# A change to a kernel

A Trainium2 kernel in Tile. Each change is traced through the code before it is run; then its result is given, and at the end why.

## The kernel

This version passes the check below. Parts that the changes do not touch are left out, as marked.

~~~python
from contextlib import ExitStack
from functools import partial
import concourse.bass as bass
import concourse.tile as tile
from concourse import mybir
from concourse.ap import dram_disjoint_views
from concourse.masks import make_identity
from concourse._compat import with_exitstack
F32 = mybir.dt.float32
I32 = mybir.dt.int32
BF16 = mybir.dt.bfloat16
U32 = mybir.dt.uint32
AF = mybir.ActivationFunctionType
ALU = mybir.AluOpType
AX = mybir.AxisListType
PSUM = bass.MemoryType.PSUM
P = 128
BIG = 3.0e38
LN_EPS = 1e-5
ATTN_EPS = 1.1920928955078125e-07
@with_exitstack
def macaron_kernel(
# ... lines 23 to 39 left out
):
    nc = tc.nc
    B, N, D = x.shape
    E = wexp.shape[1]
    WROW = wexp.shape[2]
    HD = 16
    H = D // HD
    NT = N // P
    NC = D // P
    NS = ws1.shape[1] // P
    TB = 512
    TPB = TB // P
    NB = N // TB
    NG = 4
    EPG = E // NG
    T = B * N
    K = 2
    RB = 256
    NR = RB // P
    CAP = T + P
    DR = D + 8
    SKIP = 1 << 24
    HT = TPB
    VL = 8
    N1 = ((T - N) * K - E * (RB - 1)) // RB // VL * VL
    N2 = -(-((K * T - E) // P + E - NR * N1) // VL) * VL
    NBLK = N1 + N2 // NR
    NBH = -(-max(N1, N2 + 1) // VL) * VL
    MB = T // P
    USUAL = (K * T) // RB + E // NR // 2 + 1
    GC = P // HT
    const = ctx.enter_context(tc.tile_pool(name="const", bufs=1))
    wp = ctx.enter_context(tc.tile_pool(name="weights", bufs=1))
    xpool = ctx.enter_context(tc.tile_pool(name="xres", bufs=4))
    big = ctx.enter_context(tc.tile_pool(name="big", bufs=3))
    mid = ctx.enter_context(tc.tile_pool(name="mid", bufs=3))
    rp = ctx.enter_context(tc.tile_pool(name="route", bufs=1))
    ps_h = ctx.enter_context(tc.tile_pool(name="ps_h", bufs=2, space=PSUM))
    ps_y = ctx.enter_context(tc.tile_pool(name="ps_y", bufs=2, space=PSUM))
    ps_m = ctx.enter_context(tc.tile_pool(name="ps_m", bufs=2, space=PSUM))
    x_v = x.rearrange("b (p j) d -> b p j d", p=P)
    out_v = out.rearrange("b (p j) d -> b p j d", p=P)
# ... lines 82 to 85 left out
    ys_v = ys_d.rearrange("(k b p j) d -> k b p j d", k=K, b=B, p=P)
    xk_d = [tc.dram_tile([P, NT, D], F32, name=f"xk_{b}") for b in range(B)]
    xt_d = [tc.dram_tile([NB, P, NC, TB], F32, name=f"xt_{b}") for b in range(B)]
    def load_x(b, src, pieces=1):
        xt = xpool.tile([P, NT, D], F32, tag="x", name=f"x_{b}")
        n = NT // pieces
        for i in range(pieces):
            nc.sync.dma_start(
                out=xt[:, i * n : (i + 1) * n, :], in_=src[:, i * n : (i + 1) * n, :]
            )
        return xt
    xs = {0: load_x(0, x_v[0], 4)}
    ws1_sb = wp.tile([P, NC, NS * P], F32, name="ws1_sb")
    ws3_sb = wp.tile([P, NC, NS * P], F32, name="ws3_sb")
    ws2_sb = wp.tile([P, NS, D], F32, name="ws2_sb")
    nc.sync.dma_start(out=ws1_sb[:], in_=ws1.rearrange("(c p) i -> p c i", p=P))
    nc.sync.dma_start(out=ws3_sb[:], in_=ws3.rearrange("(c p) i -> p c i", p=P))
    gwT = wp.tile([P, NC, GC], F32, name="gwT")
    nc.vector.memset(gwT[:], 0.0)
    nc.sync.dma_start(out=gwT[:, :, 0:E], in_=gate_wT.rearrange("(c p) e -> p c e", p=P))
    bc = const.tile([P, 2 * NS], F32, name="bc")
    nc.sync.dma_start(out=bc[:], in_=bcol)
    nc.sync.dma_start(out=ws2_sb[:], in_=ws2.rearrange("(s p) d -> p s d", p=P))
    xs[1] = load_x(1, x_v[1], 2)
    gb = const.tile([P, E], F32, name="gb")
    nc.sync.dma_start(out=gb[:], in_=gate_b.partition_broadcast(P))
    hb2 = const.tile([P, D], F32, name="hb2")
    nc.sync.dma_start(out=hb2[:], in_=bs2.partition_broadcast(P))
    nc.vector.tensor_scalar(hb2[:], hb2[:], 0.5, None, ALU.mult)
    bpj = const.tile([P, D], F32, name="bpj")
    nc.sync.dma_start(out=bpj[:], in_=b_proj.partition_broadcast(P))
    wall = wp.tile([P, E, WROW], F32, name="wall")
    wqk_sb = wp.tile([P, NC, 2 * D], F32, name="wqk_sb")
    wv_sb = wp.tile([P, NC, D], F32, name="wv_sb")
    wproj_sb = wp.tile([P, NC, D], F32, name="wproj_sb")
    def load_late_weights():
        for g in range(4):
            es = slice(g * E // 4, (g + 1) * E // 4)
            nc.sync.dma_start(out=wall[:, es, :], in_=wexp[:, es, :])
        nc.sync.dma_start(out=wqk_sb[:], in_=w_qkT.rearrange("(c p) f -> p c f", p=P))
        nc.sync.dma_start(out=wv_sb[:], in_=w_v.rearrange("(c p) f -> p c f", p=P))
        nc.sync.dma_start(out=wproj_sb[:], in_=w_projT.rearrange("(c p) f -> p c f", p=P))
    ident = const.tile([P, P], F32, name="ident")
    make_identity(nc, ident[:])
    eps_ln = const.tile([P, 1], F32, name="eps_ln")
    nc.gpsimd.memset(eps_ln[:], LN_EPS)
    early = rp.tile([P, 1], F32, tag="rstd", name="early", bufs=2)
    nc.scalar.activation(early[:], eps_ln[:], AF.Sqrt)
    def ramp(n, first, step, name):
        t = const.tile([P, n], F32, name=name)
        nc.gpsimd.iota(
            t[:], pattern=[[step, n]], base=first, channel_multiplier=0,
            allow_small_or_imprecise_dtypes=True,
        )
        return t
# ... lines 141 to 144 left out
    before = const.tile([P, NG, NG], F32, name="before")
# ... lines 146 to 150 left out
    headmask = const.tile([P, P // HD, HD], F32, name="headmask")
# ... lines 152 to 161 left out
    ones = const.tile([P, P], F32, name="ones")
    nc.gpsimd.memset(ones[:], 1.0)
    ones_c = const.tile([P, P], BF16, name="ones_c")
    nc.gpsimd.memset(ones_c[:], 1.0)
    nlow = const.tile([P, P], BF16, name="nlow")
# ... lines 167 to 169 left out
        base=0, channel_multiplier=1,
    )
    scanm = const.tile([P, E, NT], BF16, name="scanm")
    nc.gpsimd.memset(scanm[:], 1.0)
    nc.gpsimd.memset(scanm[:, :, 0:1], 0.0)
    def half(tag, shape, name, dtype=F32):
        bufs = {"xn": 8, "xnT": 6, "k": 2}[tag]
        return big.tile(shape, dtype, tag=tag, name=name, bufs=bufs)
    def layernorm(xt, name, res, width, parts=1):
        n = NT // parts
        for part in range(parts):
            mv = rp.tile([P, n, 2], F32, tag="mv", name=f"mv_{name}_{part}", bufs=2)
            for t in range(n):
                st = rp.tile([P, 6], F32, tag="st", name=f"st_{name}_{part}_{t}", bufs=4)
# ... lines 184 to 187 left out
            rstd = rp.tile([P, n], F32, tag="rstd", name=f"rstd_{name}_{part}", bufs=2)
            nc.scalar.activation(rstd[:], mv[:, :, 1], AF.Sqrt, bias=eps_ln[:])
            nc.vector.reciprocal(rstd[:], rstd[:])
            nmr = rp.tile([P, n], F32, tag="nmr", name=f"nmr_{name}_{part}", bufs=2)
# ... lines 192 to 204 left out
    def transposed(xns, name, res):
        for nb, xn in enumerate(xns):
            xnT = half("xnT", [P, NC, TB], f"xnT_{name}_{nb}")
            for c in range(NC):
                pt = ps_m.tile([P, TPB, P], F32, tag="m", name=f"pt_{name}_{nb}_{c}")
                for t in range(TPB):
                    nc.tensor.transpose(
                        pt[:, t, :], xn[:, t, c * P : (c + 1) * P], ident[:]
                    )
                nc.scalar.copy(xnT[:, c, :], pt.rearrange("p t n -> p (t n)"))
            res.append(xnT)
            yield
    def tile_of(halves, c, j):
        return halves[j // HT][:, c, (j % HT) * P : (j % HT + 1) * P]
    def pick_first_max(vals, n, name, oh):
        mx = rp.tile([P, NT], F32, tag="mx", name=f"mx_{name}")
# ... lines 221 to 231 left out
    def new_base(which):
        base = rp.tile([P, E], F32, tag="base", name=f"base_{which}", bufs=2)
        nc.gpsimd.tensor_copy(base[:], eoff[:])
        return base
    def route(base, which, b, xns, xnT, fine=False):
        name = f"{which}_{b}"
        pgT = ps_m.tile([P, NB, P], F32, tag="m", name=f"pgT_{name}")
        for nb in range(NB):
# ... lines 240 to 246 left out
        gT = mid.tile([P, NB, P], F32, tag="hb", name=f"gT_{name}", bufs=3)
        nc.scalar.copy(gT[:], pgT[:])
        yield
        pgs = ps_m.tile([P, NT, GC], F32, tag="m", name=f"pg_{name}")
        for nb in range(NB):
# ... lines 252 to 256 left out
        sm = rp.tile([P, NT], F32, tag="sm", name=f"sm_{name}")
        pr = rp.tile([P, NT, E], F32, tag="pr", name=f"pr_{name}")
# ... lines 259 to 269 left out
        sc = rp.tile([P, NT, E], F32, tag="sc", name=f"sc_{name}")
# ... lines 271 to 275 left out
        hi = rp.tile([P, npair], F32, tag="hi", name=f"hi_{name}")
        lo = rp.tile([P, npair], F32, tag="lo", name=f"lo_{name}")
# ... lines 278 to 281 left out
        gs = rp.tile([P, NT, NG], F32, tag="gs", name=f"gs_{name}")
        g2 = rp.tile([P, NT * NG], F32, tag="g2", name=f"g2_{name}")
        l2 = rp.tile([P, NT * NG], F32, tag="l2", name=f"l2_{name}")
# ... lines 285 to 291 left out
        cg = rp.tile([P, NT, NG, NG], F32, tag="cum", name=f"cg_{name}")
# ... lines 293 to 299 left out
        won = rp.tile([P, NT, NG], F32, tag="won", name=f"won_{name}")
        lost = rp.tile([P, NT, NG], F32, tag="lost", name=f"lost_{name}")
# ... lines 302 to 314 left out
        oh = rp.tile([P, NT, K, E], F32, tag="oh", name=f"oh_{name}")
        rest = rp.tile([P, NT, E], F32, tag="sel", name=f"rest_{name}")
# ... lines 317 to 320 left out
        sel = rp.tile([P, E, NT], BF16, tag="sel", name=f"sel_{name}")
        cum = rp.tile([P, E, NT], BF16, tag="cum", name=f"cum_{name}")
# ... lines 323 to 331 left out
        pr_ = ps_m.tile([P, E * NT + E], F32, tag="m", name=f"prk_{name}")
# ... lines 333 to 344 left out
        tmp2 = rp.tile([P, NT, K, E], F32, tag="tmp", name=f"tmpw_{name}")
# ... lines 346 to 348 left out
        cw = rp.tile([P, NT, K], F32, tag="cw", name=f"cw_{name}", bufs=2)
        nc.vector.tensor_reduce(cw[:], tmp2[:], axis=AX.X, op=ALU.add)
        rk = rp.tile([P, E, NT], F32, tag="sc", name=f"rk_{name}")
# ... lines 352 to 356 left out
        tmp = rp.tile([P, NT, K, E], F32, tag="tmp", name=f"tmp_{name}")
# ... lines 358 to 362 left out
        row = rp.tile([P, NT, K], F32, tag="row", name=f"row_{name}")
        nc.vector.tensor_reduce(row[:], tmp[:], axis=AX.X, op=ALU.add)
        rowi = rp.tile([P, NT, K], I32, tag="rowi", name=f"rowi_{name}", bufs=2)
# ... lines 366 to 393 left out
    def counts(base, name, unit):
        cnt = rp.tile([1, E], F32, tag="cnt", name=f"cnt_{name}", bufs=2)
        nc.vector.tensor_tensor(cnt[:], base[0:1, :], eoff[0:1, :], ALU.subtract)
        nc.vector.tensor_scalar(cnt[:], cnt[:], 1.0 / unit, None, ALU.mult)
        return cnt
    def whole(cnt, name, op):
        more = half("xn", [1, E, MB], f"more_{name}")
        nc.vector.tensor_tensor(
            more[:], cnt[:].unsqueeze(2).to_broadcast([1, E, MB]),
            iblk[0:1, 0:MB].unsqueeze(1).to_broadcast([1, E, MB]), op,
        )
        nblk = rp.tile([1, E], F32, tag="nb", name=f"nb_{name}")
        nc.vector.tensor_reduce(nblk[:], more[:], axis=AX.X, op=ALU.add)
        return nblk
    def listed(nblk, off, name, res, unit):
        end = rp.tile([1, E], F32, tag="end", name=f"end_{name}")
        nc.vector.tensor_tensor_scan(end[:], ones[0:1, 0:E], nblk[:], 0.0, ALU.mult, ALU.add)
        after = half("xn", [1, NBH, E], f"after_{name}", BF16)
# ... lines 412 to 420 left out
        if off is not None:
            step = rp.tile([1, E], F32, tag="step", name=f"step_{name}")
# ... lines 423 to 426 left out
        nc.vector.tensor_tensor(
            after[:], after[:], step[:].unsqueeze(1).to_broadcast([1, NBH, E]), ALU.mult
        )
        nc.vector.tensor_reduce(rv, after[:], axis=AX.X, op=ALU.add)
        yield
        nc.vector.tensor_scalar(ok, ev, float(E), float(unit), ALU.is_lt, ALU.mult)
        nc.vector.tensor_tensor(rv, iblk[0:1, :], rv, ALU.subtract)
        if off is not None:
            nc.vector.tensor_tensor(
                rv, rv, off[:, 0:1].to_broadcast([1, NBH]), ALU.add
            )
        nc.vector.tensor_tensor(rv, rv, ok, ALU.mult)
        nc.vector.scalar_tensor_tensor(rv, ev, float(CAP), rv, ALU.mult, ALU.add)
        if off is not None:
            nc.vector.tensor_copy(rv[:, N2 : N2 + 1], end[:, E - 1 : E])
        rmap = rp.tile([1, NBH], I32, tag="rmap", name=f"rmap_{name}", bufs=2)
        nc.vector.tensor_copy(rmap[:], rv)
        nc.vector.tensor_scalar(ev, ev, float(E - 1), None, ALU.min)
        emap = rp.tile([1, NBH], I32, tag="emap", name=f"emap_{name}", bufs=2)
        nc.vector.tensor_copy(emap[:], ev)
        res.append((emap, rmap))
        yield
    def first_map(base, which):
        name = f"{which}a"
        cnt = counts(base, name, RB)
        nc.vector.tensor_scalar(cnt[:], cnt[:], -1.0, None, ALU.add)
        nblk = whole(cnt, name, ALU.is_ge)
        maps = []
        for _ in listed(nblk, None, name, maps, RB):
            pass
        end = rp.tile([1, E], F32, tag="done", name=f"done_{name}", bufs=2)
        nc.vector.tensor_tensor_scan(end[:], ones[0:1, 0:E], nblk[:], 0.0, ALU.mult, ALU.add)
        nc.vector.tensor_tensor(end[:], end[:], nblk[:], ALU.subtract)
        nc.vector.tensor_scalar(end[:], end[:], -1.0, float(N1), ALU.mult, ALU.add)
        nc.vector.tensor_scalar(end[:], end[:], 0.0, None, ALU.max)
        nc.vector.tensor_tensor(end[:], end[:], nblk[:], ALU.min)
        nc.vector.tensor_scalar(end[:], end[:], float(NR), None, ALU.mult)
        fill = half("xn", [P, DR], f"fill_{which}")
        nc.gpsimd.memset(fill[:], 0.0)
        nc.gpsimd.memset(fill[:, D : D + 1], float(SKIP))
        return maps, end, fill
    def second_map(base, which, maps, done):
        name = f"{which}b"
        last = rp.tile([1, E], I32, tag="last", name=f"last_{which}")
        nc.vector.tensor_copy(last[:], base[0:1, :])
        nblk = whole(counts(base, name, P), name, ALU.is_gt)
        nc.vector.tensor_tensor(nblk[:], nblk[:], done[:], ALU.subtract)
        yield last
        yield from listed(nblk, done, name, maps, P)
    def fill_up(last, fill):
        v = xs_views[B * NT * K + E]
        nc.sync.dma_start(out=v[E * CAP : E * CAP + P, :], in_=fill[:])
        for e in range(E):
            if e % VL == 0:
                _, lv = nc.values_load_multi_w_load_instructions(
                    last[0:1, e : e + VL], engines=[mybir.EngineType.SP],
                    min_val=0, max_val=E * CAP - P,
                    skip_runtime_bounds_check_because="counts of rows are at most all tokens",
                )
            v = xs_views[B * NT * K + e]
            nc.sync.dma_start(out=v[bass.ds(lv[e % VL], P), :], in_=fill[:])
            if e % 2:
                yield
    def behind(routing, base, which, maps, done, fill):
        for _ in range(7):
            next(routing)
            yield
        other = second_map(base, which, maps, done)
        last = next(other)
        yield
        fills = fill_up(last, fill)
        live = True
        while live:
            live = False
            for g in (routing, routing, other, fills):
                if next(g, StopIteration) is not StopIteration:
                    live = True
                    yield
    def blocks(maps, which, steps, between):
        ENG = mybir.EngineType
        W2 = 2 * NC * P + 2
        evals, rvals = {}, {}
        xg, b2c, wc, at, xgT, hh = {}, {}, {}, {}, {}, {}
        def values(i):
            n, lst = (NR, 1) if i >= N1 else (1, 0)
            emap, rmap = maps[lst]
            o = (i - lst * N1) * n // VL * VL
            _, rl = nc.values_load_multi_w_load_instructions(
                rmap[0:1, o : o + VL], engines=[ENG.SP],
                min_val=0, max_val=E * CAP,
                skip_runtime_bounds_check_because="the lists hold such values only",
            )
            _, el = nc.values_load_multi_w_load_instructions(
                emap[0:1, o : o + VL], engines=[ENG.SP, ENG.DVE, ENG.PE] + [ENG.Activation] * lst,
                min_val=0, max_val=E - 1,
                skip_runtime_bounds_check_because="the lists hold such values only",
            )
            b0 = lst * N1 + o // n
            for k in range(VL // n):
                rvals[b0 + k] = rl[k * n : (k + 1) * n]
                evals[b0 + k] = el[k * n : (k + 1) * n]
        def begins(i):
            return i % VL == 0 if i < N1 else (i - N1) % (VL // NR) == 0
        def rows(i):
            xg[i] = mid.tile([P, NR, DR], F32, tag="u1", name=f"xg_{which}_{i}", bufs=4)
            if i < N1:
                src = xs_views[B * NT * K + E + 1] if i else xs_d
                nc.sync.dma_start(
                    out=xg[i][:],
                    in_=src[bass.ds(rvals[i][0], RB), :].rearrange("(p s) d -> p s d", s=NR),
                )
                return
            for s in range(NR):
                nc.sync.dma_start(
                    out=xg[i][:, s, :], in_=xs_d[bass.ds(rvals[i][s], P), :]
                )
        def bias(i):
            if i < N1:
                b2c[i] = mid.tile([P, 1, D], F32, tag="b2c", name=f"b2c_{which}_{i}", bufs=4)
            else:
                b2c[i] = half("xn", [P, NR, D], f"b2c_{which}_{i}")
            for s, e in enumerate(evals[i]):
                nc.sync.dma_start(
                    out=b2c[i][:, s, :], in_=be2[bass.ds(e, 1), :].to_broadcast([P, D])
                )
        def weights(i):
            if i < N1:
                wc[i] = big.tile([P, 1, W2], F32, tag="wc", name=f"wc_{which}_{i}", bufs=3)
            else:
                wc[i] = half("xn", [P, NR, W2], f"wc_{which}_{i}")
            for s, e in enumerate(evals[i]):
                copy = nc.scalar.copy if s else nc.vector.tensor_copy
                copy(wc[i][:, s : s + 1, :], wall[:, bass.ds(e, 1), 0:W2])
        def transpose(i):
            pt = ps_m.tile([P, NC, RB], F32, tag="m", name=f"pxg_{which}_{i}")
            for s in range(NR):
                for c in range(NC):
                    nc.tensor.transpose(
                        pt[:, c, s * P : (s + 1) * P], xg[i][:, s, c * P : (c + 1) * P],
                        ident[:],
                    )
            xgT[i] = mid.tile([P, NC, RB], F32, tag="u2", name=f"xgT_{which}_{i}", bufs=3)
            nc.scalar.copy(xgT[i][:], pt[:])
            at[i] = mid.tile([P, NR, 2], F32, tag="at", name=f"at_{which}_{i}", bufs=6)
            nc.vector.tensor_copy(at[i][:, :, 0:1].bitcast(I32), xg[i][:, :, D : D + 1])
            nc.vector.tensor_copy(at[i][:, :, 1:2], xg[i][:, :, D + 1 : D + 2])
            xg.pop(i)
        def first(i):
            p1 = ps_h.tile([P, RB], F32, tag="p1", name=f"q1_{which}_{i}")
            p3 = ps_h.tile([P, RB], F32, tag="p3", name=f"q3_{which}_{i}")
            w, t = wc.pop(i), xgT.pop(i)
            n = RB // len(evals[i])
            parts = [(s, slice(s * n, (s + 1) * n)) for s in range(RB // n)]
            for pt_, o in ((p1, 0), (p3, NC * P)):
                for s, cs in parts:
                    for c in range(NC):
                        nc.tensor.matmul(
                            pt_[:, cs], w[:, s, o + c * P : o + (c + 1) * P], t[:, c, cs],
                            start=(c == 0), stop=(c == NC - 1),
                        )
            h = mid.tile([P, RB], F32, tag="hb", name=f"hb_{which}_{i}", bufs=3)
            for s, cs in parts:
                nc.scalar.activation(h[:, cs], p1[:, cs], AF.Silu, bias=w[:, s, W2 - 2 : W2 - 1])
                nc.vector.scalar_tensor_tensor(
                    h[:, cs], p3[:, cs], w[:, s, W2 - 1 : W2], h[:, cs], ALU.add, ALU.mult
                )
            hh[i] = h
        def second(i):
            py = ps_y.tile([P, NR, D], F32, tag="y", name=f"qy_{which}_{i}")
            yo = mid.tile([P, NR, D], F32, tag="u3", name=f"yo_{which}_{i}", bufs=4)
            h, a, b2 = hh.pop(i), at.pop(i), b2c.pop(i)
            w2s = [wall[:, bass.ds(e, 1), W2 : W2 + D] for e in evals[i]]
            for s in range(NR):
                nc.tensor.matmul(
                    py[:, s : s + 1, :], h[:, s * P : (s + 1) * P], w2s[s % len(w2s)],
                    start=True, stop=True,
                )
            for s in range(NR):
                nc.scalar.activation(
                    yo[:, s, :], py[:, s, :], AF.Copy, scale=a[:, s, 1:2]
                )
                nc.vector.scalar_tensor_tensor(
                    yo[:, s, :], b2[:, s % b2.shape[1], :], a[:, s, 1:2], yo[:, s, :],
                    ALU.mult, ALU.add,
                )
                nc.gpsimd.indirect_dma_start(
                    out=ys_views[i * NR + s][:, :],
                    out_offset=bass.IndirectOffsetOnAxis(
                        ap=a[:, s, 0:1].bitcast(I32), axis=0
                    ),
                    in_=yo[:, s, :], in_offset=None,
                    bounds_check=K * T - 1, oob_is_err=False,
                )
        AHEAD = 4
        BIAS = 1
        BEHIND = 2
        def pipeline(lo, hi):
            if not begins(lo):
                values(lo)
            for i in range(lo, min(lo + AHEAD, hi)):
                if begins(i):
                    values(i)
                rows(i)
                if i < lo + BIAS:
                    bias(i)
            weights(lo)
            weights(lo + 1)
            transpose(lo)
            for i in range(lo, hi + BEHIND):
                n = i + AHEAD
                if n < hi:
                    if begins(n):
                        values(n)
                    rows(n)
                if i + BIAS < hi:
                    bias(i + BIAS)
                if i + 2 < hi:
                    weights(i + 2)
                if i + 1 < hi:
                    transpose(i + 1)
                if i < hi:
                    first(i)
                if i >= lo + BEHIND:
                    second(i - BEHIND)
                if lo == 0 and i <= hi:
                    next(steps, None)
                    for act in between.get(i, ()):
                        act()
        with tc.manual_schedule():
            pipeline(0, USUAL)
            _, (mv,) = nc.values_load_multi_w_load_instructions(
                maps[1][1][0:1, N2 : N2 + 1],
                engines=[ENG.SP, ENG.DVE, ENG.PE, ENG.Activation, ENG.Pool],
                min_val=0, max_val=N2,
                skip_runtime_bounds_check_because="there are at most so many half blocks",
            )
            with tc.If(mv > (USUAL - N1) * NR):
                pipeline(USUAL, NBLK)
    def shared_units(xt, xnT, name):
        for nb in range(NB):
            nc.vector.tensor_tensor(
                xt[:, nb * HT : (nb + 1) * HT, :], xt[:, nb * HT : (nb + 1) * HT, :],
                hb2[:].unsqueeze(1).to_broadcast([P, HT, D]), ALU.add,
            )
            hs = []
            for s in range(NS):
                p1 = ps_h.tile([P, TB], F32, tag="p1", name=f"p1_{name}_{nb}_{s}")
                p3 = ps_h.tile([P, TB], F32, tag="p3", name=f"p3_{name}_{nb}_{s}")
                for pt, w in ((p1, ws1_sb), (p3, ws3_sb)):
                    for c in range(NC):
                        nc.tensor.matmul(
                            pt[:], w[:, c, s * P : (s + 1) * P], xnT[nb][:, c, :],
                            start=(c == 0), stop=(c == NC - 1),
                        )
                h = mid.tile([P, TB], F32, tag="u2", name=f"hs_{name}_{nb}_{s}", bufs=3)
                nc.scalar.activation(h[:], p1[:], AF.Silu, bias=bc[:, s : s + 1])
                nc.vector.scalar_tensor_tensor(
                    h[:], p3[:], bc[:, NS + s : NS + s + 1], h[:], ALU.add, ALU.mult
                )
                hs.append(h)
                yield
            for t0 in range(0, TPB, 2):
                py = ps_y.tile([P, 2, D], F32, tag="y", name=f"py_{name}_{nb}_{t0}")
                for t in (t0, t0 + 1):
                    for s in range(NS):
                        nc.tensor.matmul(
                            py[:, t - t0, :], hs[s][:, t * P : (t + 1) * P], ws2_sb[:, s, :],
                            start=(s == 0), stop=(s == NS - 1),
                        )
                j = nb * TPB + t0
                nc.vector.scalar_tensor_tensor(
                    xt[:, j : j + 2, :], py[:], 0.5, xt[:, j : j + 2, :], ALU.mult, ALU.add
                )
                yield
    def combine(which, b, xt):
        for j in range(0, NT, 2):
            for k in range(K):
                y = mid.tile([P, 2, D], F32, tag="u1", name=f"y_{which}_{b}_{j}_{k}", bufs=4)
                nc.sync.dma_start(out=y[:], in_=ys_v[k, b, :, j : j + 2, :])
                nc.vector.tensor_tensor(
                    xt[:, j : j + 2, :], xt[:, j : j + 2, :], y[:], ALU.add
                )
            yield
    def attention(b, xt, axn, axnT):
        kh, qh = [], []
        ks = mid.tile([P, NB, D], F32, tag="u3", name=f"ks_{b}", bufs=4)
        pgs = [
            ps_h.tile([P, D], F32, tag="p3", name=f"pgs_{b}_{c}") for c in range(NC)
        ]
        nc.vector.tensor_tensor(
            xt[:], xt[:], bpj[:].unsqueeze(1).to_broadcast([P, NT, D]), ALU.add
        )
        for j in range(NT):
            nb, t = divmod(j, HT)
            if t == 0:
                kh.append(half("k", [P, HT, D], f"k_{b}_{nb}"))
                qh.append(half("xn", [P, HT, D], f"q_{b}_{nb}"))
            pk = ps_h.tile([P, 2, D], F32, tag="p1", name=f"pk_{b}_{j}")
            for c in range(NC):
                nc.tensor.matmul(
                    pk.rearrange("p k d -> p (k d)"), tile_of(axnT, c, j), wqk_sb[:, c, :],
                    start=(c == 0), stop=(c == NC - 1),
# ... lines 729 to 731 left out
            for c in range(NC):
                nc.tensor.matmul(
                    pgs[c][:], axn[nb][:, t, c * P : (c + 1) * P], kh[nb][:, t, :],
                    start=(j == 0), stop=(j == NT - 1),
                )
            if t == HT - 1:
                nc.vector.tensor_reduce(
                    ks[:, nb, :], kh[nb].rearrange("p j d -> p d j"), axis=AX.X, op=ALU.add
                )
            yield
        pks = ps_y.tile([P, D], F32, tag="y", name=f"pks_{b}")
        for nb in range(NB):
            nc.tensor.matmul(
                pks[:], ones[:], ks[:, nb, :], start=(nb == 0), stop=(nb == NB - 1)
            )
        ksb = mid.tile([P, D], F32, tag="b2c", name=f"ksb_{b}", bufs=4)
        nc.scalar.copy(ksb[:], pks[:])
        gs = big.tile([P, NC, D], F32, tag="wc", name=f"gsum_{b}", bufs=3)
# ... lines 750 to 753 left out
        for nb in range(NB):
            den = rp.tile([P, HT, H], F32, tag="den", name=f"den_{b}_{nb}", bufs=1)
            qk = half("k", [P, HT, D], f"qk_{b}_{nb}")
            nc.vector.tensor_tensor(
                qk[:], qh[nb][:], ksb[:].unsqueeze(1).to_broadcast([P, HT, D]), ALU.mult
            )
            nc.vector.tensor_reduce(
                den[:], qk.rearrange("p j (h d) -> p j h d", d=HD), axis=AX.X, op=ALU.add
            )
            nc.vector.tensor_scalar(den[:], den[:], ATTN_EPS, None, ALU.add)
            nc.vector.reciprocal(den[:], den[:])
            qv = qh[nb].rearrange("p j (h d) -> p j h d", d=HD)
            nc.vector.tensor_tensor(
                qv, qv, den[:].unsqueeze(3).to_broadcast([P, HT, H, HD]), ALU.mult
            )
            yield
        cm = mid.tile([P, NC, P], F32, tag="hb", name=f"cm_{b}", bufs=3)
        for c2 in range(NC):
            pcx = ps_h.tile([P, P], F32, tag="p3", name=f"pcx_{b}_{c2}")
            for c in range(NC):
                nc.tensor.matmul(
                    pcx[:], wv_sb[:, c, c2 * P : (c2 + 1) * P],
                    gs[:, c, c2 * P : (c2 + 1) * P], start=(c == 0), stop=(c == NC - 1),
                )
            nc.vector.tensor_tensor(cm[:, c2, :], pcx[:], mask2d, ALU.mult)
        mm = big.tile([P, NC, D], F32, tag="wc", name=f"mm_{b}", bufs=3)
        for c2 in range(NC):
            pm = ps_y.tile([P, D], F32, tag="y", name=f"pm_{b}_{c2}")
            nc.tensor.matmul(pm[:], cm[:, c2, :], wproj_sb[:, c2, :], start=True, stop=True)
            nc.scalar.copy(mm[:, c2, :], pm[:])
        yield
        yield from transposed(qh, f"q{b}", qT)
        for j in range(0, NT, 2):
            pp = ps_y.tile([P, 2, D], F32, tag="y", name=f"pp_{b}_{j}")
            for t in range(2):
                for c in range(NC):
                    nc.tensor.matmul(
                        pp[:, t, :], tile_of(qT, c, j + t), mm[:, c, :],
                        start=(c == 0), stop=(c == NC - 1),
                    )
            nc.vector.tensor_tensor(xt[:, j : j + 2, :], pp[:], xt[:, j : j + 2, :], ALU.add)
            yield
    def part(gen, n):
        for _ in range(n):
            next(gen, None)
            yield
    def run(*gens):
        live = [g for g in gens if g is not None]
        while live:
            for g in list(live):
                if next(g, StopIteration) is StopIteration:
                    live.remove(g)
    xns, xnTs = {}, {}
    def normed(which, b):
        xns[b], xnTs[b] = [], []
        parts = NT // 2 if (which, b) == (0, 0) else 1
        yield from layernorm(xs[b], f"f{which}_{b}", xns[b], DR, parts)
        yield from transposed(xns[b], f"f{which}_{b}", xnTs[b])
    LATE = 3
    base = new_base(0)
    for r in range(B + 1):
        if r == 1:
            load_late_weights()
        if 2 <= r + 1 < B:
            xs[r + 1] = load_x(r + 1, x_v[r + 1])
        s = r - 2
        routing = None
        if r >= 1:
            routing = route(base, 0, r - 1, xns.pop(r - 1), xnTs[r - 1], r == B)
        if r == B:
            maps, done, fill = first_map(base, 0)
            steps = behind(routing, base, 0, maps, done, fill)
        if r == B - 1:
            run(routing)
        run(
            normed(0, r) if r < B else None,
            routing if r < B else part(routing, 2),
            shared_units(xs[s], xnTs.pop(s), f"s0_{s}") if s >= 0 else None,
        )
        if 0 <= s < B - LATE:
            nc.sync.dma_start(out=xk_d[s][:], in_=xs.pop(s)[:])
    tc.no_sync_barrier()
    def park(b, j):
        nc.sync.dma_start(out=xk_d[b][:, j : j + 1, :], in_=xs[b][:, j : j + 1, :])
    def fetch(b, j):
        if j == 0:
            xs[b] = xpool.tile([P, NT, D], F32, tag="x", name=f"xf_{b}")
        nc.sync.dma_start(out=xs[b][:, j : j + 1, :], in_=xk_d[b][:, j : j + 1, :])
    def by_block(acts):
        res = {}
        for i, a in enumerate(acts):
            res.setdefault(N1 + i * (USUAL - N1) // len(acts), []).append(a)
        return res
    moves = [partial(fetch, 0, j) for j in range(NT)]
    for b in range(B - LATE, B - 1):
        moves += [partial(park, b, j) for j in range(NT)]
    moves += [partial(fetch, 1, j) for j in range(NT)]
    blocks(maps, 0, steps, by_block(moves))
    for b in range(B - LATE, B - 1):
        xs.pop(b)
    s = B - 1
    late = shared_units(xs[s], xnTs.pop(s), f"s0_{s}")
    base = new_base(1)
    axns, last = {}, []
    def begin(b):
        yield from combine(0, b, xs[b])
        axns[b] = ([], [])
        yield from layernorm(xs[b], f"a{b}", axns[b][0], D)
        yield from transposed(axns[b][0], f"a{b}", axns[b][1])
    def finish(b):
        yield from normed(1, b)
        if b < B - LATE:
            nc.sync.dma_start(out=xk_d[b][:], in_=xs.pop(b)[:])
            for nb in range(NB):
                nc.sync.dma_start(out=xt_d[b][nb], in_=xnTs[b][nb][:])
        if b == B - 1:
            last.extend(first_map(base, 1))
        routing = route(base, 1, b, xns.pop(b), xnTs[b], b == B - 1)
        if b == B - 1:
            last.append(routing)
            routing = part(routing, 2)
        yield from routing
    for r in range(B + 2):
        if 2 <= r + 1 < B - 1:
            xs[r + 1] = load_x(r + 1, xk_d[r + 1])
        s = r - 3
        run(
            finish(r - 2) if r >= 2 else None,
            attention(r - 1, xs[r - 1], *axns.pop(r - 1)) if 1 <= r <= B else None,
            begin(r) if r < B else None,
            late if r == 0 else None,
            shared_units(xs[s], xnTs.pop(s), f"s1_{s}") if s >= B - LATE else None,
        )
        if r == 0:
            nc.sync.dma_start(out=xk_d[B - 1][:], in_=xs.pop(B - 1)[:])
        if r == B - 2:
            xs[B - 1] = load_x(B - 1, xk_d[B - 1])
    s = B - 1
    run(shared_units(xs[s], xnTs.pop(s), f"s1_{s}"))
    tc.no_sync_barrier()
    def reload(b):
        xs[b] = load_x(b, xk_d[b])
        xnTs[b] = []
        for nb in range(NB):
            xnT = half("xnT", [P, NC, TB], f"xnTr_{b}_{nb}")
            nc.sync.dma_start(out=xnT[:], in_=xt_d[b][nb])
            xnTs[b].append(xnT)
    def reload_part(b, nb, c):
        if (nb, c) == (0, 0):
            xnTs[b] = []
        if c == 0:
            xnTs[b].append(half("xnT", [P, NC, TB], f"xnTr_{b}_{nb}"))
        nc.sync.dma_start(out=xnTs[b][nb][:, c, :], in_=xt_d[b][nb][:, c, :])
    moves = [partial(fetch, 0, j) for j in range(NT)]
    moves += [partial(reload_part, 0, nb, c) for nb in range(NB) for c in range(NC)]
    maps, done, fill, routing = last
    blocks(maps, 1, behind(routing, base, 1, maps, done, fill), by_block(moves))
    late = list(range(B - LATE, B))
    for b in range(B - LATE):
        if b + 1 < B - LATE:
            reload(b + 1)
        run(
            shared_units(xs[b], xnTs.pop(b), f"s1_{b}"),
            combine(1, late[0], xs[late[0]]) if late else None,
            combine(1, b, xs[b]),
        )
        for o in (late.pop(0), b) if late else (b,):
            nc.sync.dma_start(out=out_v[o], in_=xs.pop(o)[:])
_SHAPE = (8, 1024, 256)
def kernel(**inputs):
    import numpy as _np
    import concourse.bacc as _bacc
    from concourse.bass_utils import run_bass_kernel_spmd as _run
    a = {k: _np.asarray(v) for k, v in inputs.items()}
    f = lambda n: a["L0_ffn_" + n]
    E, NS = f("be1").shape[0], f("bs1").shape[0] // P
    D = f("We1").shape[1]
    by_chunk = lambda w: w.reshape(E, D // P, P, P).transpose(2, 0, 1, 3).reshape(P, E, -1)
    wexp = _np.concatenate(
        [
            by_chunk(f("We1")), by_chunk(f("We3")),
            f("be1").T[:, :, None], f("be3").T[:, :, None],
            f("We2").transpose(1, 0, 2),
        ],
        axis=2,
    )
    bcol = _np.concatenate([f("bs1").reshape(NS, P).T, f("bs3").reshape(NS, P).T], axis=1)
    w_qkv = a["L0_attn_w_qkv"]
    given = {
        "x": a["L0_attn_x"],
        "w_qkT": w_qkv[: 2 * D].T,
        "w_v": w_qkv[2 * D :].T,
        "w_projT": a["L0_attn_w_proj"].T,
        "b_proj": a["L0_attn_b_proj"],
        "gate_wT": f("gate_w").T,
        "gate_b": f("gate_b"),
        "wexp": wexp,
        "be2": f("be2"),
        "ws1": f("ws1"),
        "ws2": f("ws2"),
        "ws3": f("ws3"),
        "bs2": f("bs2"),
        "bcol": bcol,
    }
    nc = _bacc.Bacc("TRN2", target_bir_lowering=False, num_devices=1)
    arrays, args = {}, []
    for name, v in given.items():
        v = _np.ascontiguousarray(v)
        arrays[f"in_{name}_dram"] = v
        args.append(
            nc.dram_tensor(
                f"in_{name}_dram", v.shape, mybir.dt.from_np(v.dtype), kind="ExternalInput"
            ).ap()
        )
    args.append(nc.dram_tensor("out_0_dram", _SHAPE, F32, kind="ExternalOutput").ap())
    with tile.TileContext(nc) as tc:
        macaron_kernel(tc, *args)
    r = _run(nc, [arrays], core_ids=[0])
    return r.results[0]["out_0_dram"]
~~~

## The check

Each version is built for the chip and then run in the instruction-level simulator with its race detector on. The run must end, and the outputs must be finite and agree with the reference within bounds. A version can fail by a data race, a semaphore race, a deadlock, NaN or inf, wrong values, a read of memory that it has not written, or a refusal by the build. The simulator fills memory that was never written with NaN and refuses most reads of bytes that still belong to an earlier tile. Tile gives a tile its slot at its first write; tiles of one tag take their slots in the order in which the code first writes them, while other ready work may be reordered; a deadlock over slots is found when the kernel is built.

## Change 1, to the kernel above

~~~diff
--- before.py
+++ after.py
@@ -502,7 +502,7 @@
                 if next(g, StopIteration) is not StopIteration:
                     live = True
                     yield
-    def blocks(maps, which, steps, between):
+    def blocks(maps, which, steps, between, tail):
         ENG = mybir.EngineType
         W2 = 2 * NC * P + 2
         evals, rvals = {}, {}
@@ -660,44 +660,61 @@
                 min_val=0, max_val=N2,
                 skip_runtime_bounds_check_because="there are at most so many half blocks",
             )
+            tail()
             with tc.If(mv > (USUAL - N1) * NR):
                 pipeline(USUAL, NBLK)
-    def shared_units(xt, xnT, name):
+    def hidden(xnT, s, h, name):
+        p1 = ps_h.tile([P, TB], F32, tag="p1", name=f"p1_{name}_{s}")
+        p3 = ps_h.tile([P, TB], F32, tag="p3", name=f"p3_{name}_{s}")
+        for pt, w in ((p1, ws1_sb), (p3, ws3_sb)):
+            for c in range(NC):
+                nc.tensor.matmul(
+                    pt[:], w[:, c, s * P : (s + 1) * P], xnT[:, c, :],
+                    start=(c == 0), stop=(c == NC - 1),
+                )
+        nc.scalar.activation(h[:], p1[:], AF.Silu, bias=bc[:, s : s + 1])
+        nc.vector.scalar_tensor_tensor(
+            h[:], p3[:], bc[:, NS + s : NS + s + 1], h[:], ALU.add, ALU.mult
+        )
+    def add_bias(xh):
+        nc.vector.tensor_tensor(
+            xh, xh, hb2[:].unsqueeze(1).to_broadcast([P, HT, D]), ALU.add
+        )
+    def outputs(xh, hs, name):
+        for t0 in range(0, TPB, 2):
+            py = ps_y.tile([P, 2, D], F32, tag="y", name=f"py_{name}_{t0}")
+            for t in (t0, t0 + 1):
+                for s in range(NS):
+                    nc.tensor.matmul(
+                        py[:, t - t0, :], hs[s][:, t * P : (t + 1) * P], ws2_sb[:, s, :],
+                        start=(s == 0), stop=(s == NS - 1),
+                    )
+            nc.vector.scalar_tensor_tensor(
+                xh[:, t0 : t0 + 2, :], py[:], 0.5, xh[:, t0 : t0 + 2, :], ALU.mult, ALU.add
+            )
+            yield
+    def spare(name):
+        return big.tile([P, TB], F32, tag="wc", name=name, bufs=3)
+    def half_of(xt, nb):
+        return xt[:, nb * HT : (nb + 1) * HT, :]
+    def shared_units(xt, xnT, name, late_bias=False):
         for nb in range(NB):
-            nc.vector.tensor_tensor(
-                xt[:, nb * HT : (nb + 1) * HT, :], xt[:, nb * HT : (nb + 1) * HT, :],
-                hb2[:].unsqueeze(1).to_broadcast([P, HT, D]), ALU.add,
-            )
+            xh = half_of(xt, nb)
+            if not late_bias:
+                add_bias(xh)
             hs = []
             for s in range(NS):
-                p1 = ps_h.tile([P, TB], F32, tag="p1", name=f"p1_{name}_{nb}_{s}")
-                p3 = ps_h.tile([P, TB], F32, tag="p3", name=f"p3_{name}_{nb}_{s}")
-                for pt, w in ((p1, ws1_sb), (p3, ws3_sb)):
-                    for c in range(NC):
-                        nc.tensor.matmul(
-                            pt[:], w[:, c, s * P : (s + 1) * P], xnT[nb][:, c, :],
-                            start=(c == 0), stop=(c == NC - 1),
-                        )
-                h = mid.tile([P, TB], F32, tag="u2", name=f"hs_{name}_{nb}_{s}", bufs=3)
-                nc.scalar.activation(h[:], p1[:], AF.Silu, bias=bc[:, s : s + 1])
-                nc.vector.scalar_tensor_tensor(
-                    h[:], p3[:], bc[:, NS + s : NS + s + 1], h[:], ALU.add, ALU.mult
-                )
-                hs.append(h)
+                if late_bias and nb == 0:
+                    hs.append(spare(f"hs_{name}_{nb}_{s}"))
+                else:
+                    hs.append(
+                        mid.tile([P, TB], F32, tag="u2", name=f"hs_{name}_{nb}_{s}", bufs=3)
+                    )
+                hidden(xnT[nb], s, hs[s], f"{name}_{nb}")
                 yield
-            for t0 in range(0, TPB, 2):
-                py = ps_y.tile([P, 2, D], F32, tag="y", name=f"py_{name}_{nb}_{t0}")
-                for t in (t0, t0 + 1):
-                    for s in range(NS):
-                        nc.tensor.matmul(
-                            py[:, t - t0, :], hs[s][:, t * P : (t + 1) * P], ws2_sb[:, s, :],
-                            start=(s == 0), stop=(s == NS - 1),
-                        )
-                j = nb * TPB + t0
-                nc.vector.scalar_tensor_tensor(
-                    xt[:, j : j + 2, :], py[:], 0.5, xt[:, j : j + 2, :], ALU.mult, ALU.add
-                )
-                yield
+            if late_bias:
+                add_bias(xh)
+            yield from outputs(xh, hs, f"{name}_{nb}")
     def combine(which, b, xt):
         for j in range(0, NT, 2):
             for k in range(K):
@@ -842,17 +859,22 @@
     def by_block(acts):
         res = {}
         for i, a in enumerate(acts):
-            res.setdefault(N1 + i * (USUAL - N1) // len(acts), []).append(a)
+            res.setdefault(VL + i * (USUAL - 2 * VL) // len(acts), []).append(a)
         return res
+    def steps_of(gen, n):
+        for _ in range(n):
+            next(gen)
     moves = [partial(fetch, 0, j) for j in range(NT)]
     for b in range(B - LATE, B - 1):
         moves += [partial(park, b, j) for j in range(NT)]
-    moves += [partial(fetch, 1, j) for j in range(NT)]
-    blocks(maps, 0, steps, by_block(moves))
+    for b in range(1, LATE):
+        moves += [partial(fetch, b, j) for j in range(NT)]
+    s = B - 1
+    late = shared_units(xs[s], xnTs.pop(s), f"s0_{s}", True)
+    blocks(maps, 0, steps, by_block(moves), partial(steps_of, late, NS))
     for b in range(B - LATE, B - 1):
         xs.pop(b)
-    s = B - 1
-    late = shared_units(xs[s], xnTs.pop(s), f"s0_{s}")
+    tc.no_sync_barrier()
     base = new_base(1)
     axns, last = {}, []
     def begin(b):
@@ -874,14 +896,14 @@
             routing = part(routing, 2)
         yield from routing
     for r in range(B + 2):
-        if 2 <= r + 1 < B - 1:
+        if LATE <= r + 1 < B - 1:
             xs[r + 1] = load_x(r + 1, xk_d[r + 1])
         s = r - 3
         run(
+            late if r == 0 else None,
             finish(r - 2) if r >= 2 else None,
             attention(r - 1, xs[r - 1], *axns.pop(r - 1)) if 1 <= r <= B else None,
             begin(r) if r < B else None,
-            late if r == 0 else None,
             shared_units(xs[s], xnTs.pop(s), f"s1_{s}") if s >= B - LATE else None,
         )
         if r == 0:
@@ -891,34 +913,105 @@
     s = B - 1
     run(shared_units(xs[s], xnTs.pop(s), f"s1_{s}"))
     tc.no_sync_barrier()
-    def reload(b):
-        xs[b] = load_x(b, xk_d[b])
+    own = [(b, nb) for b in range(B - LATE) for nb in range(NB)]
+    NH = len(own)
+    AT_HAND = 3
+    xh, hs, left, todo = {}, {}, {}, list(range(2, B - LATE))
+    for b in range(B - LATE):
         xnTs[b] = []
-        for nb in range(NB):
-            xnT = half("xnT", [P, NC, TB], f"xnTr_{b}_{nb}")
-            nc.sync.dma_start(out=xnT[:], in_=xt_d[b][nb])
-            xnTs[b].append(xnT)
     def reload_part(b, nb, c):
-        if (nb, c) == (0, 0):
-            xnTs[b] = []
         if c == 0:
             xnTs[b].append(half("xnT", [P, NC, TB], f"xnTr_{b}_{nb}"))
         nc.sync.dma_start(out=xnTs[b][nb][:, c, :], in_=xt_d[b][nb][:, c, :])
+    def fetch_half(b, nb, t):
+        if t == 0:
+            xh[b, nb] = half("k", [P, HT, D], f"xf_{b}_{nb}")
+        j = nb * HT + t
+        nc.sync.dma_start(out=xh[b, nb][:, t : t + 1, :], in_=xk_d[b][:, j : j + 1, :])
+    def halves(b):
+        for nb in range(NB):
+            xh[b, nb] = half_of(xs[b], nb)
+    def first(h, s):
+        if s == 0:
+            hs[h] = []
+        b, nb = own[h]
+        name = f"hs_s1_{h}_{s}"
+        hs[h].append(mid.tile([P, TB], F32, tag="u1", name=name, bufs=4) if h else spare(name))
+        hidden(xnTs[b][nb], s, hs[h][s], f"s1_{h}")
+    def first_half():
+        for s in range(NS):
+            first(0, s)
     moves = [partial(fetch, 0, j) for j in range(NT)]
-    moves += [partial(reload_part, 0, nb, c) for nb in range(NB) for c in range(NC)]
+    moves += [partial(fetch_half, 1, nb, t) for nb in range(NB) for t in range(HT)]
+    moves += [
+        partial(reload_part, b, nb, c)
+        for b in range(AT_HAND) for nb in range(NB) for c in range(NC)
+    ]
     maps, done, fill, routing = last
-    blocks(maps, 1, behind(routing, base, 1, maps, done, fill), by_block(moves))
-    late = list(range(B - LATE, B))
-    for b in range(B - LATE):
-        if b + 1 < B - LATE:
-            reload(b + 1)
-        run(
-            shared_units(xs[b], xnTs.pop(b), f"s1_{b}"),
-            combine(1, late[0], xs[late[0]]) if late else None,
-            combine(1, b, xs[b]),
-        )
-        for o in (late.pop(0), b) if late else (b,):
-            nc.sync.dma_start(out=out_v[o], in_=xs.pop(o)[:])
+    blocks(
+        maps, 1, behind(routing, base, 1, maps, done, fill), by_block(moves), first_half
+    )
+    waiting = [(b, nb) for b in range(B - LATE, B) for nb in range(NB)]
+    order, rest = [], list(own)
+    while waiting or rest:
+        order += waiting[:1] + rest[:1]
+        waiting, rest = waiting[1:], rest[1:]
+    ys = {}
+    def load_ys(u):
+        b, nb = order[u]
+        for k in range(K):
+            ys[u, k] = half("xn", [P, HT, D], f"y_1_{u}_{k}")
+            nc.sync.dma_start(
+                out=ys[u, k][:], in_=ys_v[k, b, :, nb * HT : (nb + 1) * HT, :]
+            )
+    def store(key, what):
+        left[key].discard(what)
+        if left[key]:
+            return
+        b, nb = key
+        if key != own[-1]:
+            nc.gpsimd.dma_start(out=half_of(out_v[b], nb), in_=xh[key][:])
+        if b >= B - LATE and nb == NB - 1 and todo:
+            n = todo.pop(0)
+            xs[n] = load_x(n, xk_d[n])
+            halves(n)
+    def add_ys(u):
+        x_ = xh[order[u]]
+        for k in range(K):
+            nc.vector.tensor_tensor(x_[:], x_[:], ys.pop((u, k))[:], ALU.add)
+        if u + 4 < len(order):
+            load_ys(u + 4)
+        store(order[u], "y")
+    with tc.manual_schedule():
+        for b in [0] + list(range(B - LATE, B)):
+            halves(b)
+        left.update({key: {"y"} if key[0] >= B - LATE else {"y", "s"} for key in order})
+        for u in range(4):
+            load_ys(u)
+        u = 0
+        for h in range(NH):
+            adds = [] if h == 0 else [u] if h == 1 else [u, u + 1]
+            adds = [a for a in adds if a < len(order)]
+            u += len(adds)
+            for s in range(max(NS, len(adds))):
+                if h + 1 < NH and s < NS:
+                    first(h + 1, s)
+                for a in adds[s : s + 1]:
+                    add_ys(a)
+            b, nb = own[h]
+            if nb == NB - 1 and b + AT_HAND < B - LATE:
+                for i in range(NB):
+                    for c in range(NC):
+                        reload_part(b + AT_HAND, i, c)
+            add_bias(xh[b, nb][:])
+            for i, _ in enumerate(outputs(xh[b, nb], hs.pop(h), f"s1_{h}")):
+                if h == NH - 1:
+                    js = slice(nb * HT + 2 * i, nb * HT + 2 * i + 2)
+                    nc.sync.dma_start(
+                        out=out_v[b][:, js, :], in_=xh[b, nb][:, 2 * i : 2 * i + 2, :]
+                    )
+            store(own[h], "s")
+        assert u == len(order) and not any(left.values())
 _SHAPE = (8, 1024, 256)
 def kernel(**inputs):
     import numpy as _np
~~~

### Trace

1. Inventory.
 - `blocks` gains `tail()`, called between `pipeline(0, USUAL)` plus the load of `mv`, and `tc.If`.
 - `shared_units` is split into `hidden` (p1, p3), `add_bias`, `outputs` (ps_y) and `spare` (tag "wc", bufs 3); `late_bias` moves the bias add behind the hidden part.
 - `by_block` starts at VL instead of N1. Phase 0 also fetches batch 2, and `late` is created before `blocks`.
 - A `no_sync_barrier` is added, the loader starts at `LATE <= r + 1`, and `late` comes first in `run`.
 - The end is rewritten: halves of batch 1 in tag "k", six xnT tiles, hidden tiles in "u1", ys tiles in "xn", Pool stores, all in a manual schedule.

2. Constants. B=8, N=1024, D=256 give T=8192, NT=8, NB=2, HT=4, NC=2. E is not printed as a number; E=16 fits the layout: N1=(14336-4080)//256=40, N2=64, NBLK=72, USUAL=64+4+1=69. NS is not printed either. "u2" with 3 buffers suggests 2; step 8 returns to it.

3. Does the earlier start of the moves break slots of tag "x" (4) in phase 0? Live tiles are x_5, x_6 and x_7; x_0 to x_4 were stored. The 40 moves sit at 8 + i*53//40, that is blocks 8 to 59, all inside `range(0, 69)`. `fetch(0, 0)` takes the slot of x_4. Moves 8 to 23 park 5 and 6, and only then do fetches 1 and 2 need those slots. `shared_units` of 5 and 6 ended at r=7 and r=8, so the parked values are complete. The parks precede the fetches on SP, and slot release waits on their completion. No move depends on a step of `behind`.

4. Is the loader loop still consistent? After phase 0 the tiles are 0, 1, 2 and 7. At r=0 `late` finishes and x_7 is stored and popped. r=2 loads 3 into that slot; r=3 loads 4 into the slot of 0, stored by `finish(0)` at r=2. r=4 loads 5 after 1, r=5 loads 6 after 2, and r=6 loads 7 after 3, stored at r=5. Every batch has a loader: 0 to 2 by fetch, 3 to 6 by `load_x`, 7 at `r == B - 2`.

5. Does `partial(steps_of, late, NS)` stop at the right yield? With `late_bias` and nb=0, each `next` runs one `hidden` and yields. After NS calls both hidden tiles are written and no bias or output has been issued. The next call runs `add_bias(xh)` then `outputs`, so the bias enters once. For nb=1 the tiles come from "u2".

6. Can a spare in "wc" collide with the If? `pipeline(USUAL, NBLK)` has i >= 69 > N1=40, and there `weights` uses `half("xn", ...)`, so "wc" is untouched. A spare is 2048 bytes against 514*4=2056, which fits. Attention's `gs` and `mm` write "wc" from r=1 on, after `late` drained at r=0. In the tail, p1 and p3 are [P,512] fp32, one bank each; earlier holders have readers already issued. The total stays at 2+2+2+2=8 banks.

7. Who fills the phase 1 inputs? Moves number 8+8+12=28, at blocks 8 to 59. x_0 takes the fourth "x" slot beside 5, 6 and 7. Two "k" tiles hold batch 1; `kh` and `qk` ended with attention. Six xnT tiles need all six slots: the reads by s1_7 precede the blocks, and the routing of batch 7 appears to read xnT before its first yields, which `part(routing, 2)` consumed; those lines are partly left out. `first_half` reads `xnTs[0][0]`, loaded by move 17. `xt_d` and `xk_d` for b<5 were written in `finish`.

8. "u1" in the end loop. h=0 is in "wc". At h=0, `first(1, s)` takes 2 slots; at h=1, `first(2, s)` takes 2 more, total 4. At h=2, `first(3, s)` needs the slots of h=1, whose `outputs` was issued at h=1. With NS=2 that closes exactly. With NS=3 it would want 6 of 4 slots. The printed lines do not fix NS; the 4 buffers look sized for 2. Bytes are 2048 against 2*264*4=2112.

9. `order` is (5,0),(0,0),(5,1),(0,1),(6,0),(1,0),(6,1),(1,1),(7,0),(2,0),(7,1),(2,1),(3,0),(3,1),(4,0),(4,1). Adds: h=0 none, h=1 [0], h=2 [1,2], h=3 [3,4], up to h=8 [13,14], h=9 [15]. The sum is 16, so the assert on `u` holds.

10. Does `xh` exist before each use? Unit 2, (5,1), at h=2 pops 2 from `todo`; its bias comes at h=4 and its unit 9 at h=6. Unit 6, (6,1), at h=4 loads 3, used at h=6. Unit 10, (7,1), at h=6 loads 4, used at h=8. The load into the slot of x_5 must wait for both Pool stores: units 0 and 2 issued them earlier, and release depends on every accessor. Those stores wait only for DVE adds already issued, so SP, Pool and DVE form no cycle.

11. ys tiles: 4 units times 2 fill the 8 "xn" slots, 4096 bytes each against 4224. `load_ys(u + 4)` follows the two adds that read unit u. The reads go through `ys_v` on `ys_d`, as `combine` did, while scatters go through `ys_views`; the same tracked tensor orders them.

12. xnT refill: at h=1, batch 3 takes the tiles of batch 0, last read by `first(1, s)` at h=0. At h=3, batch 4 takes those of batch 1, last read at h=2. `first(6, 0)` at h=5 and `first(8, 0)` at h=7 come later.

13. Stores. (0,0) loses "s" at h=0 and "y" at h=2, then is stored once. (4,1) is skipped by `key != own[-1]` and written in two pieces of two rows after unit 15, which precedes its `outputs`. All `left` sets end empty. A plain, uncast DMA from GpSimd is allowed; the Trainium skill gives casts and accumulation as what ties a DMA to that queue. DVE operands are SBUF except `py`, `p3`: one PSUM input each.

14. Weighing. No printed line breaks an order, a slot count or an index. The riskiest access is the reuse of the x_5 slot by `load_x(2)` inside the manual schedule, closed by the release that waits for both stores. What remains is NS above 2, or an unseen limit on tiles living across the If. The forecast is that it passes.

Verdict before the run: it passes the check (chance of passing: 82 in 100).

### Result

The version passed the check. It also gave the right result on a Trainium2 chip.

## Why change 1 passed

A near version deadlocked:

~~~text
DeadlockException: Deadlock detected!
Tile xgT_0_69_6018 (needed by I-5957, BassTileConditionalBlock from kernel.py::664) is waiting for a slot of tag 'u2' of pool 'mid' (bufs=3); only 2 of that tag's slots are held (by hs_s0_7_0_0_5939, hs_s0_7_0_1_5948), but this control-flow block can't start until as many are free as its body uses.
If the tiles on a line above must be live at the same time, raise bufs= for their tag or give some of them another tag.
  line 1054, in kernel: with tile.TileContext(nc) as tc:
~~~

From that version to this one:

~~~diff
--- before.py
+++ after.py
@@ -694,4 +694,6 @@
             )
             yield
+    def spare(name):
+        return big.tile([P, TB], F32, tag="wc", name=name, bufs=3)
     def half_of(xt, nb):
         return xt[:, nb * HT : (nb + 1) * HT, :]
@@ -703,5 +705,10 @@
             hs = []
             for s in range(NS):
-                hs.append(mid.tile([P, TB], F32, tag="u2", name=f"hs_{name}_{nb}_{s}", bufs=3))
+                if late_bias and nb == 0:
+                    hs.append(spare(f"hs_{name}_{nb}_{s}"))
+                else:
+                    hs.append(
+                        mid.tile([P, TB], F32, tag="u2", name=f"hs_{name}_{nb}_{s}", bufs=3)
+                    )
                 hidden(xnT[nb], s, hs[s], f"{name}_{nb}")
                 yield
@@ -929,5 +936,6 @@
             hs[h] = []
         b, nb = own[h]
-        hs[h].append(mid.tile([P, TB], F32, tag="u1", name=f"hs_s1_{h}_{s}", bufs=4))
+        name = f"hs_s1_{h}_{s}"
+        hs[h].append(mid.tile([P, TB], F32, tag="u1", name=name, bufs=4) if h else spare(name))
         hidden(xnTs[b][nb], s, hs[h][s], f"s1_{h}")
     def first_half():
~~~

The easiest place to break is `tail()`, which stands before `with tc.If(mv > (USUAL - N1) * NR):`. It writes NS hidden tiles whose reader, `outputs`, comes only after the block, so those tiles hold their slots across it. The rule comes from the message: a control-flow block cannot start until as many slots of a tag are free as its body uses for tiles first written in it.

The body is `pipeline(USUAL, NBLK)`, blocks 69 to 71, which writes three `xgT` tiles in tag "u2" with `bufs=3`. In the near version `hs_s0_7_0_0` and `hs_s0_7_0_1` held two of them. One was free, and their release stood behind the block.

Here `hs.append(spare(f"hs_{name}_{nb}_{s}"))` puts them in "wc". The body never writes that tag, because `weights` uses `half("xn", ...)` once `i >= N1`, and N1 is 40.

The third hunk does the same for `first_half`. In the near version its two tiles sat in "u1" (4 slots), while the body writes three `xg` tiles there. Two free slots for three tiles would likely stall as well; not run, since the build stopped at the block of phase 0.

The trace in hindsight. The forecast was right. Step 6 decided it: the spare is in "wc", which the If body does not write. It did not state the rule that the block waits for free slots, and step 14 ranked the x_5 slot reuse as riskier, leaving "an unseen limit on tiles living across the If" open; the near version's message names that limit.

Step 7 is false in "loaded by move 17": counted from 0, `xnTs[0][0]` is loaded by moves 16 and 17, one per `c`. The finding stands.

Steps 2 and 8 guessed NS. The message lists only two held hidden tiles, so NS is 2, and `xgT_0_69` agrees with USUAL=69. Step 7 on batch 7's routing and step 11 on `ys_v` against `ys_views` rested on left-out lines.

To carry over. When tiles are written before a `tc.If` and read only after it, count for each of their tags the slots that the block's body uses, and check that this many stay free beside the held tiles, or give the held tiles a tag that the body does not write.
